# A change to a kernel

A Trainium2 kernel in Tile. Each change is traced through the code before it is run; then its result is given, and at the end why.

## The inputs

From the reference program:

~~~python
kernel_name = 'mk_gps_d1_gnn_r8_d37a01'
~~~

The reference program's inputs, by name, type and shape:

~~~text
x: float32 [6250, 256]
src: int32 [100000]
dst: int32 [100000]
L0_gnn_W_w: float32 [256, 256]
L0_gnn_W_b: float32 [256]
L0_gnn_a_w: float32 [512]
L0_gnn_a_b: float32 [1]
L0_mix_Wq: float32 [256, 256]
L0_mix_Wkv: float32 [512, 256]
L0_mix_Wproj: float32 [256, 256]
L0_mix_bproj: float32 [256]
L0_ffn_router_w: float32 [8, 256]
L0_ffn_w1: float32 [8, 256, 256]
L0_ffn_b1: float32 [8, 256]
L0_ffn_w2: float32 [8, 256, 256]
L0_ffn_b2: float32 [8, 256]
~~~

## The kernel

This version passes the check below. Parts that the changes do not touch are left out, as marked.

~~~python
import struct
from contextlib import ExitStack
import concourse.bass as bass
import concourse.tile as tile
from concourse import mybir
from concourse.masks import make_identity
from concourse._compat import with_exitstack
F32 = mybir.dt.float32
F16 = mybir.dt.float16
BF16 = mybir.dt.bfloat16
I32 = mybir.dt.int32
I16 = mybir.dt.int16
# ... lines 13 to 15 left out
AX = mybir.AxisListType
PSUM = bass.MemoryType.PSUM
DRAM = bass.MemoryType.DRAM
P = 128
N = 6250
D = 256
E = 100000
H = 8
NX = 8
NT = (N + P - 1) // P
NP = NT * P
CH = 17
CAP = CH * P
SLOTS = P * 1024
KB = 0x3C000000
PADSRC = 7000
RW = 516
RF = RW // 2
GR = 4
TILE_GROUPS = [list(range(g, min(g + GR, NT))) for g in range(0, NT, GR)]
def bits_to_float(b):
    return struct.unpack("<f", struct.pack("<I", b))[0]
def rows_of(t):
    return min(P, N - t * P)
@with_exitstack
def gps_kernel(ctx: ExitStack, tc: tile.TileContext, x, src, dst, W_w, W_b, a_w, a_b,
               Wq, Wkv, Wproj, bproj, router_w, w1, b1, w2, b2, out):
    nc = tc.nc
    V, S, G, T, SP = nc.vector, nc.scalar, nc.gpsimd, nc.tensor, nc.sync
    cpool = ctx.enter_context(tc.tile_pool(name="const", bufs=1))
    dpool = ctx.enter_context(tc.tile_pool(name="dram", bufs=1, space=DRAM))
    def const(shape, dt, name):
        return cpool.tile(shape, dt, name=name, tag=name)
    table = dpool.tile([NP, RF], F32, name="table")
    keys_d = dpool.tile([SLOTS], I32, name="keys_d")
    srcs_d = dpool.tile([SLOTS], I16, name="srcs_d")
    x2p_d = [dpool.tile([len(g) * P, D], F32, name=f"x2p_d{i}") for i, g in enumerate(TILE_GROUPS)]
    ident = const([P, P], F32, "ident")
    make_identity(nc, ident)
    ident16 = const([P, P], F16, "ident16")
    V.tensor_copy(ident16, ident)
    ones = const([P, P], F32, "ones")
    V.memset(ones, 1.0)
    ones16 = const([P, P], F16, "ones16")
    V.memset(ones16, 1.0)
    mhalf = const([P, GR], F32, "mhalf")
    V.memset(mhalf, -0.5)
    iota_sc = const([P, P, CH], F16, "iota_sc")
    G.iota(iota_sc, pattern=[[1, P], [0, CH]], base=0, channel_multiplier=0,
           allow_small_or_imprecise_dtypes=True)
    nid = const([P, NT], F32, "nid")
    G.iota(nid, pattern=[[P, NT]], base=0, channel_multiplier=1,
           allow_small_or_imprecise_dtypes=True)
    frd = const([P, NT, 2], F32, "frd")
    frm = const([P, NT, 4], BF16, "frm")
    st_i = const([1, NT + 1], I32, "st_i")
    shift = const([P, 1], F32, "shift")
    w1h = const([P, 2, NX, D], F16, "w1h")
    w1l = const([P, 2, NX, D], F16, "w1l")
    w2h = const([P, 2, NX, D], F16, "w2h")
    w2l = const([P, 2, NX, D], F16, "w2l")
    rwh = const([P, 2, NX], F16, "rwh")
    rwl = const([P, 2, NX], F16, "rwl")
    b1t = const([P, 2, NX], F32, "b1t")
    b2s = const([3 * NX, D], F16, "b2s")
    def split(hi, lo, v):
        S.copy(hi, v)
        V.tensor_tensor(lo, v, hi, op=ALU.subtract)
    with ExitStack() as pro:
        wp = pro.enter_context(tc.tile_pool(name="pro", bufs=1))
        rp = pro.enter_context(tc.tile_pool(name="prot", bufs=2))
        srt_ps = pro.enter_context(tc.tile_pool(name="srtp", bufs=1, space=PSUM))
        pps = pro.enter_context(tc.tile_pool(name="pps", bufs=1, space=PSUM))
        sI = wp.tile([125, 800], I32, name="sI")
        SP.dma_start(out=sI, in_=src.rearrange("(p c) -> p c", p=125))
        dI = wp.tile([125, 800], I32, name="dI")
        S.dma_start(out=dI, in_=dst.rearrange("(p c) -> p c", p=125))
        K0 = wp.tile([P, 1024], F32, name="K0")
        G.memset(K0, bits_to_float(KB | (PADSRC << 13)))
        V.tensor_scalar(sI, sI, 13, KB, op0=ALU.logical_shift_left, op1=ALU.bitwise_or)
        V.tensor_tensor(K0[:125, :800].bitcast(I32), sI, dI, op=ALU.bitwise_or)
        def load_T(dst_h, dst_l, w, rows):
            for r in range(0, rows, P):
                wt = rp.tile([P, D], F32, name="wt", tag="xn")
                SP.dma_start(out=wt, in_=w[r:r + P, :])
                for kc in range(2):
                    p = pps.tile([P, 512], F32, name="p_wt", tag="xt")
                    T.transpose(p[:, :P], wt[:, kc * P:(kc + 1) * P], ident)
                    if dst_l is None:
                        S.copy(dst_h[:, kc, r:r + P], p[:, :P])
                    else:
                        split(dst_h[:, kc, r:r + P], dst_l[:, kc, r:r + P], p[:, :P])
# ... lines 108 to 111 left out
        SP.dma_start(out=we[:, :, :D], in_=W_w.rearrange("(k p) o -> p k o", p=P))
        acol = wp.tile([P, 4], F32, name="acol")
        with nc.allow_non_contiguous_dma(reason="a_w by column"):
            SP.dma_start(out=acol, in_=a_w.rearrange("(j p) -> p j", p=P))
        wwt = wp.tile([P, 2, D], F32, name="wwt")
        load_T_tmp = wwt
        for r in range(2):
            for kc in range(2):
                p = pps.tile([P, 512], F32, name="p_wt", tag="xt")
                T.transpose(p[:, :P], we[:, r, kc * P:(kc + 1) * P], ident)
                S.copy(load_T_tmp[:, kc, r * P:(r + 1) * P], p[:, :P])
        for r in range(2):
            p = pps.tile([P, 512], F32, name="p_wt", tag="xt")
            for kc in range(2):
                T.matmul(p[:, :2], wwt[:, kc, r * P:(r + 1) * P], acol[:, kc::2],
                         start=(kc == 0), stop=(kc == 1))
            S.copy(we[:, r, D:], p[:, :2])
        split(weh, wel, we)
        be = wp.tile([1, NW], F32, name="be")
        SP.dma_start(out=be[:, :D], in_=W_b[None, :])
        bcol = wp.tile([P, 2], F32, name="bcol")
        ab = wp.tile([1, 1], F32, name="ab")
        with nc.allow_non_contiguous_dma(reason="bias by column"):
            SP.dma_start(out=bcol, in_=W_b.rearrange("(k p) -> p k", p=P))
            SP.dma_start(out=ab, in_=a_b[None, :])
        p = pps.tile([P, 512], F32, name="p_wt", tag="xt")
        for kc in range(2):
            T.matmul(p[0:1, :2], bcol[:, kc:kc + 1], acol[:, kc::2], start=(kc == 0), stop=(kc == 1))
        S.copy(be[:, D:], p[0:1, :2])
        V.tensor_tensor(be[:, D + 1:], be[:, D + 1:], ab, op=ALU.add)
        def bias_rows(b, w, name):
# ... lines 143 to 145 left out
            SP.dma_start(out=two[0:1, :], in_=hl[:, 0, :])
            SP.dma_start(out=two[1:2, :], in_=hl[:, 1, :])
# ... lines 148 to 158 left out
        SP.dma_start(out=bp, in_=bproj[None, :])
        bp2 = bias_rows(bp, D, "bp2")
        xT = wp.tile([P, 4, NP], F16, name="xT")
        def load_x(g):
            xt = rp.tile([P, GR, D], F32, name="xt", tag="big")
            full = [t for t in g if rows_of(t) == P]
            if full:
                n = len(full)
                SP.dma_start(out=xt[:, :n, :],
                             in_=x[full[0] * P:(full[0] + n) * P, :].rearrange("(n p) d -> p n d", p=P))
            for i, t in enumerate(g):
                r = rows_of(t)
                if r < P:
                    G.memset(xt[:, i, :], 0.0)
                    SP.dma_start(out=xt[:r, i, :], in_=x[t * P:t * P + r, :])
            return xt
        def mm3(ps, lh, w_h, w_l, last):
            k = 0
            for kc in range(2):
                for a, b in ((lh[kc], w_h), (lh[2 + kc], w_h), (lh[kc], w_l)):
                    T.matmul(ps, a, b[:, kc, :], start=(k == 0), stop=(k == 5 and last))
                    k += 1
        def elu_exp(ps):
            neg_ = rp.tile([P, D], F32, name="eneg")
            S.activation(neg_, ps, AF.Relu, scale=-1.0)
            e_ = rp.tile([P, D], F32, name="eexp")
            S.activation(e_, neg_, AF.Exp, scale=-1.0)
            return e_
        ctx_ps = pps.tile([P, 512], F32, name="ctx_ps", tag="ctx")
        def project(g):
            xt = load_x(g)
            n = len(g)
            st = rp.tile([P, GR, 6], F32, name="bst")
            mv = rp.tile([P, GR, 2], F32, name="bmv")
            rstd = rp.tile([P, GR], F32, name="rstd")
            nmr = rp.tile([P, GR], F32, name="nmr")
            for i in range(n):
                V.bn_stats(st[:, i, :], xt[:, i, :])
                V.bn_aggr(mv[:, i, :], st[:, i, :])
            G.tensor_scalar(rstd[:, :n], mv[:, :n, 1], 1e-5, None, op0=ALU.add)
            G.tensor_tensor(rstd[:, :n], rstd[:, :n], mhalf[:, :n], op=ALU.pow)
            G.tensor_tensor(nmr[:, :n], mv[:, :n, 0], rstd[:, :n], op=ALU.mult)
            G.tensor_scalar(nmr[:, :n], nmr[:, :n], -1.0, None, op0=ALU.mult)
            rt32 = rp.tile([P, GR, RF], F32, name="rt32")
            rt = rt32.bitcast(F16)
            G.memset(rt[:, :, D:D + 2], 1.0)
            for i, t in enumerate(g):
                c0 = t * P
                r = rows_of(t)
                xn = rp.tile([P, D], F32, name="xn", tag="xn")
                S.activation(xn, xt[:, i, :], AF.Identity, scale=rstd[:, i:i + 1], bias=nmr[:, i:i + 1])
                cat = rp.tile([P, 2, D], F16, name="cat", tag="cat")
                S.activation(cat[:, 0, :], xt[:, i, :], AF.Identity, scale=rstd[:, i:i + 1], bias=nmr[:, i:i + 1])
                G.tensor_tensor(cat[:, 1, :], xn, cat[:, 0, :], op=ALU.subtract)
                SP.dma_start(out=xT[:, :, c0:c0 + P], in_=cat.rearrange("p a d -> p (a d)"), transpose=True)
                lh = [xT[:, j, c0:c0 + P] for j in range(4)]
                pw = pps.tile([P, 512], F32, name="p_wh", tag="wh")
                mm3(pw[:, :NW], lh, weh, wel, False)
                T.matmul(pw[:, :NW], ones16[0:2, :], be2, start=False, stop=True)
                w32 = rp.tile([P, NW], F32, name="w32")
                S.copy(w32, pw[:, :NW])
                S.copy(rt[:, i, :D], pw[:, :D])
                G.tensor_tensor(rt[:, i, D + 4:RW], w32[:, :D], rt[:, i, :D], op=ALU.subtract)
                G.tensor_copy(frd[:, t, :], w32[:, D:])
                G.tensor_copy(rt32[:, i, P + 1:P + 2], w32[:, D:D + 1])
# ... lines 224 to 227 left out
                V.scalar_tensor_tensor(k1, pk[:, :D], 0.0, ek, op0=ALU.max, op1=ALU.add)
                v1 = rp.tile([P, D], F32, name="v1", tag="v1")
                S.copy(v1, pk[:, D:])
                for hh in range(2):
                    cs = slice(hh * P, (hh + 1) * P)
                    T.matmul(ctx_ps[:, cs], v1[:r, cs], k1[:r, cs], start=(t == 0 and hh == 0), stop=False)
                T.matmul(ctx_ps[:, 2 * P:2 * P + D], ones[:r, :], k1[:r, :], start=False, stop=(t == NT - 1))
            SP.dma_start(out=table[g[0] * P:(g[0] + n) * P, :].rearrange("(n p) w -> p n w", p=P),
                         in_=rt32[:, :n, :])
        for g in TILE_GROUPS:
            project(g)
        for dh, dl, w in ((w1h, w1l, w1), (w2h, w2l, w2)):
            for e in range(0, NX, 2):
                ws = rp.tile([P, 2, 2, D], F32, name="ws", tag="big")
                for kc in range(2):
                    SP.dma_start(out=ws[:, kc, :, :], in_=w[e:e + 2, kc * P:(kc + 1) * P, :].rearrange("e p f -> p e f"))
                G.tensor_copy(dh[:, :, e:e + 2, :], ws)
                G.tensor_tensor(dl[:, :, e:e + 2, :], ws, dh[:, :, e:e + 2, :], op=ALU.subtract)
        rws = wp.tile([NX, D], F32, name="rws")
        SP.dma_start(out=rws, in_=router_w)
        for kc in range(2):
            p = pps.tile([P, 512], F32, name="p_wt", tag="xt")
            T.transpose(p[:, :NX], rws[:, kc * P:(kc + 1) * P], ident[:NX, :NX])
            split(rwh[:, kc, :], rwl[:, kc, :], p[:, :NX])
        with nc.allow_non_contiguous_dma(reason="b1 by column"):
            for kc in range(2):
                SP.dma_start(out=b1t[:, kc, :], in_=b1[:, kc * P:(kc + 1) * P].rearrange("e p -> p e"))
        b2f = wp.tile([3 * NX, D], F32, name="b2f")
        for j in range(3):
            SP.dma_start(out=b2f[j * NX:(j + 1) * NX, :], in_=b2)
        b2h = wp.tile([3 * NX, D], F16, name="b2h")
        S.copy(b2h, b2f)
        b2l = wp.tile([3 * NX, D], F16, name="b2l")
        V.tensor_tensor(b2l, b2f, b2h, op=ALU.subtract)
        SP.dma_start(out=b2s[0:2 * NX, :], in_=b2h[0:2 * NX, :])
        SP.dma_start(out=b2s[2 * NX:, :], in_=b2l[2 * NX:, :])
        ksum = wp.tile([P, D], F32, name="ksum")
        S.copy(ksum, ctx_ps[:, 2 * P:])
        rks = wp.tile([P, D], F32, name="rks")
        V.tensor_scalar(rks, ksum, 1e-30, None, op0=ALU.max)
        V.reciprocal(rks, rks)
        ctxT = wp.tile([P, 2, P], F32, name="ctxT")
        G.memset(ctxT, 0.0)
        for hh in range(2):
            for j in range(4):
                b = slice(j * 32, (j + 1) * 32)
                c = slice(hh * P + j * 32, hh * P + (j + 1) * 32)
                V.tensor_tensor(ctxT[b, hh, b], ctx_ps[b, c], rks[b, c], op=ALU.mult)
        mph = wp.tile([P, 2, D], F16, name="mph")
        mpl = wp.tile([P, 2, D], F16, name="mpl")
        for hh in range(2):
            p = pps.tile([P, 512], F32, name="p_wt", tag="xt")
            T.matmul(p[:, :D], ctxT[:, hh, :], wpt[:, hh, :], start=True, stop=True)
            split(mph[:, hh, :], mpl[:, hh, :], p[:, :D])
        def mix(gi, g):
            n = len(g)
            xt = load_x(g)
            x2 = rp.tile([P, GR, D], F32, name="x2s")
            den = rp.tile([P, GR, H], F32, name="den")
            qks = []
            for i, t in enumerate(g):
# ... lines 289 to 293 left out
                V.scalar_tensor_tensor(q1, pq[:, :D], 0.0, eq, op0=ALU.max, op1=ALU.add)
                qk = rp.tile([P, D], F32, name="qk", bufs=GR)
                G.tensor_tensor(qk, q1, ksum, op=ALU.mult)
                V.tensor_reduce(den[:, i, :], qk.rearrange("p (h d) -> p h d", h=H), axis=AX.X, op=ALU.add)
                qks.append(qk)
            V.tensor_scalar(den[:, :n, :], den[:, :n, :], 1e-6, None, op0=ALU.max)
            V.reciprocal(den[:, :n, :], den[:, :n, :])
            for i, t in enumerate(g):
                q2 = rp.tile([P, D], F32, name="q2", tag="k1")
                G.tensor_tensor(q2.rearrange("p (h d) -> p h d", h=H), qks[i].rearrange("p (h d) -> p h d", h=H),
                                den[:, i, :].unsqueeze(2).to_broadcast([P, H, D // H]), op=ALU.mult)
                cat = rp.tile([P, 2, D], F16, name="cat", tag="cat")
                S.copy(cat[:, 0, :], q2)
                G.tensor_tensor(cat[:, 1, :], q2, cat[:, 0, :], op=ALU.subtract)
                qT = rp.tile([P, 4, P], F16, name="qT")
                SP.dma_start(out=qT, in_=cat.rearrange("p a d -> p (a d)"), transpose=True)
                po = pps.tile([P, 512], F32, name="p_o", tag="wh")
                mm3(po[:, :D], [qT[:, j, :] for j in range(4)], mph, mpl, False)
                T.matmul(po[:, :D], ones16[0:2, :], bp2, start=False, stop=True)
                V.tensor_tensor(x2[:, i, :], po[:, :D], xt[:, i, :], op=ALU.add)
            SP.dma_start(out=x2p_d[gi].rearrange("(n p) d -> p n d", p=P), in_=x2[:, :n, :])
        for gi, g in enumerate(TILE_GROUPS):
            mix(gi, g)
        with tc.high_priority():
            sgi = wp.tile([P, 8], I32, name="sgi")
            sg = wp.tile([P, 10], F32, name="sg")
            ip = wp.tile([P, 1], I32, name="ip")
            G.iota(ip, pattern=[[0, 1]], base=0, channel_multiplier=1)
            for c in range(7):
                V.tensor_scalar(sgi[:, c:c + 1], ip, c, 3, op0=ALU.logical_shift_right, op1=ALU.bitwise_and)
            V.tensor_scalar(sgi[:, 7:8], ip, 1, None, op0=ALU.bitwise_and)
            V.tensor_copy(sg[:, 0:8], sgi)
            V.tensor_scalar(sg[:, 0:7], sg[:, 0:7], -1.5, None, op0=ALU.add)
            V.tensor_tensor(sg[:, 0:7], sg[:, 0:7], sg[:, 0:7], op=ALU.mult)
            V.tensor_scalar(sg[:, 0:7], sg[:, 0:7], 1.0, None, op0=ALU.is_gt)
            V.tensor_scalar(sg[:, 0:7], sg[:, 0:7], 2.0, -1.0, op0=ALU.mult, op1=ALU.add)
            V.tensor_scalar(sg[:, 8:9], sg[:, 7:8], -2.0, 1.0, op0=ALU.mult, op1=ALU.add)
            V.tensor_scalar(sg[:, 9:10], sg[:, 7:8], 2.0, -1.0, op0=ALU.mult, op1=ALU.add)
            def neg(v, s=-1.0):
                V.tensor_scalar(v, v, s, None, op0=ALU.mult)
            def stage(d, s_, w, in_psum):
                sv = s_.rearrange("p (g two s) -> p g two s", two=2, s=w)
                dv = d.rearrange("p (g two s) -> p g two s", two=2, s=w)
                hi = sv[:, :, 1, :]
                if in_psum:
                    up = rp.tile([P, 512], F32, name="srtu")
                    uv = up.rearrange("p (g s) -> p g s", s=w)
                    S.copy(uv, hi)
                    hi = uv
                V.tensor_tensor(dv[:, :, 0, :], sv[:, :, 0, :], hi, op=ALU.min)
                V.tensor_tensor(dv[:, :, 1, :], sv[:, :, 0, :], hi, op=ALU.max)
            def swap_layout(s_):
                ps = srt_ps.tile([P, 1024], F32, name="srtp", tag="srtp")
                for j in range(8):
                    T.transpose(ps[:, j * P:(j + 1) * P], s_[:, j * P:(j + 1) * P], ident)
                return ps
            cur = rp.tile([P, 1024], F32, name="srt")
            V.tensor_copy(cur, K0)
            for k in range(1, 18):
                b = 1 << (k - 1)
                ps = False
                if k == 1:
                    neg(cur.rearrange("p (g two s) -> p g two s", two=2, s=2)[:, :, 1, :])
                elif k <= 9:
                    neg(cur.rearrange("p (g s) -> p g s", s=4 * b)[:, :, b:3 * b])
                elif k == 10:
                    neg(cur[:, :512], sg[:, 8:9])
                    neg(cur[:, 512:], sg[:, 9:10])
                else:
                    neg(cur, sg[:, k - 11:k - 10])
                if k >= 11:
                    w = 1 << (k - 11)
                    cur = swap_layout(cur)
                    ps = True
                    while w >= 1:
                        d = rp.tile([P, 1024], F32, name="srt")
                        stage(d, cur, w, ps)
                        cur, ps = d, False
                        w //= 2
                    cur = swap_layout(cur)
                    ps = True
                w = 1 << (min(k, 10) - 1)
                while w >= 1:
                    d = rp.tile([P, 1024], F32, name="srt")
                    stage(d, cur, w, ps)
                    cur, ps = d, False
                    w //= 2
            SP.dma_start(out=keys_d.rearrange("(p c) -> p c", p=P), in_=cur.bitcast(I32))
            s32 = wp.tile([P, 1024], I32, name="s32")
            V.tensor_scalar(s32, cur.bitcast(I32), 13, 0x1FFF, op0=ALU.logical_shift_right, op1=ALU.bitwise_and)
            s16 = wp.tile([P, 1024], I16, name="s16")
            V.tensor_copy(s16, s32)
            SP.dma_start(out=srcs_d.rearrange("(p c) -> p c", p=P), in_=s16)
        cnt = wp.tile([P, NT + 1], F32, name="cnt")
        negb = wp.tile([P, NT + 1], F32, name="negb")
        for t in range(NT + 1):
            G.memset(negb[:, t:t + 1], -bits_to_float(KB | (t * P << 13)) if t == 0 else
                     -bits_to_float((KB | (t * P << 13)) - 1))
        for t in range(1, NT + 1):
            sgn = rp.tile([P, 800], BF16, name="sgn")
            S.activation(sgn[:125], K0[:125, :800], AF.Sign, bias=negb[:125, t:t + 1], scale=1.0,
                         accum_out=cnt[:125, t:t + 1])
        V.memset(cnt[:, 0:1], 800.0)
        cps = pps.tile([P, 512], F32, name="cps", tag="xt")
        T.matmul(cps[0:1, :NT + 1], ones[:125, 0:1], cnt[:125, :], start=True, stop=True)
        V.tensor_scalar(st_i, cps[0:1, :NT + 1], -0.5, 0.5 * E, op0=ALU.mult, op1=ALU.add)
        V.tensor_copy(frm[:, :, 0], frd[:, :, 1])
        fra = wp.tile([P, NT], F32, name="fra")
        V.tensor_tensor(fra, frd[:, :, 1], frm[:, :, 0], op=ALU.subtract)
        V.tensor_copy(frm[:, :, 1], fra)
        V.tensor_tensor(fra, fra, frm[:, :, 1], op=ALU.subtract)
        V.tensor_copy(frm[:, :, 2], fra)
        mn = wp.tile([P, 1], F32, name="mn")
        V.tensor_reduce(mn, frd[:, :, 0], axis=AX.X, op=ALU.min)
        p = pps.tile([P, 512], F32, name="p_wt", tag="xt")
        T.transpose(p[0:1, :P], mn, ident)
        mn1 = wp.tile([1, 1], F32, name="mn1")
        V.tensor_reduce(mn1, p[0:1, :P], axis=AX.X, op=ALU.min)
        V.tensor_scalar(mn1, mn1, -1.0, 1.0, op0=ALU.mult, op1=ALU.add)
        p = pps.tile([P, 512], F32, name="p_wt", tag="xt")
        T.matmul(p[:, 0:1], ones[0:1, :], mn1, start=True, stop=True)
        V.tensor_copy(shift, p[:, 0:1])
# ... lines 416 to 629 stand in the diff
def kernel(**inputs):
    import numpy as _np
    import concourse.bacc as _bacc
    import concourse.tile as _tile
    from concourse import mybir as _mybir
    from concourse.bass_utils import run_bass_kernel_spmd as _run
    nc = _bacc.Bacc("TRN2", target_bir_lowering=False, num_devices=1)
    arrays, args = {}, []
    for name in _INS:
        a = _np.ascontiguousarray(inputs[name])
        arrays[f"in_{name}_dram"] = a
        args.append(nc.dram_tensor(f"in_{name}_dram", a.shape, _mybir.dt.from_np(a.dtype), kind="ExternalInput").ap())
    for i, (shape, dtype) in enumerate(_OUTS):
        dt = _mybir.dt.from_np(_np.dtype(dtype))
        args.append(nc.dram_tensor(f"out_{i}_dram", shape, dt, kind="ExternalOutput").ap())
    with _tile.TileContext(nc) as tc:
        gps_kernel(tc, *args)
    r = _run(nc, [arrays], core_ids=[0])
    got = tuple(r.results[0][f"out_{i}_dram"] for i in range(len(_OUTS)))
    return got[0]
~~~

## The check

Each version is built for the chip and then run in the instruction-level simulator with its race detector on. The run must end, and the outputs must be finite and agree with the reference within bounds. A version can fail by a data race, a semaphore race, a deadlock, NaN or inf, wrong values, a read of memory that it has not written, or a refusal by the build. The simulator fills memory that was never written with NaN and refuses most reads of bytes that still belong to an earlier tile. Tile gives a tile its slot at its first write; tiles of one tag take their slots in the order in which the code first writes them, while other ready work may be reordered; a deadlock over slots is found when the kernel is built.

## Change 1, to the kernel above

~~~diff
--- before.py
+++ after.py
@@ -416,214 +416,409 @@
     gp = ctx.enter_context(tc.tile_pool(name="gp", bufs=3))
     mp = ctx.enter_context(tc.tile_pool(name="mp", bufs=2))
     ps1 = ctx.enter_context(tc.tile_pool(name="ps1", bufs=1, space=PSUM))
+    nid_e = const([P, NX], F32, "nid_e")
+    G.iota(nid_e, pattern=[[1, NX]], base=0, channel_multiplier=0, allow_small_or_imprecise_dtypes=True)
+    def row(v):
+        return v.unsqueeze(1).to_broadcast([P, P, CH])
+    A = {}
+    M = {}
+    def keys(t):
+        a = A[t] = {}
+        reg = SP.value_load(st_i[0:1, t:t + 1], min_val=0, max_val=E)
+        key = mp.tile([P, CH], I32, name="key", bufs=3)
+        SP.dma_start(out=key, in_=keys_d[bass.ds(reg, CAP)].rearrange("(p c) -> p c", p=P))
+        a["srow"] = mp.tile([P, CAP], I16, name="srow", bufs=2)
+        SP.dma_start(out=a["srow"], in_=srcs_d[bass.ds(reg, CAP)].partition_broadcast(P))
+        a["x2"] = mp.tile([P, D], F32, name="x2", bufs=4)
+        SP.dma_start(out=a["x2"], in_=x2p_d[t // GR][(t % GR) * P:(t % GR + 1) * P, :])
+        a["key"] = key
+    def index(t):
+        a = A[t]
+        a["di"] = mp.tile([P, CH], I32, name="di", bufs=3)
+        V.tensor_scalar(a["di"], a["key"], 0x1FFF, None, op0=ALU.bitwise_and)
+        si = mp.tile([P, CH], I32, name="si", bufs=2)
+        V.tensor_scalar(si, a["key"], 13, 0x1FFF, op0=ALU.logical_shift_right, op1=ALU.bitwise_and)
+        a["sl"] = mp.tile([P, CH], F16, name="sl", bufs=4)
+        V.tensor_scalar(a["sl"], si, float(-t * P), None, op0=ALU.add)
     def gather(t):
-        reg = SP.value_load(st_i[0:1, t:t + 1], min_val=0, max_val=E)
-        key = mp.tile([P, CH], I32, name="key", bufs=4)
-        SP.dma_start(out=key, in_=keys_d[bass.ds(reg, CAP)].rearrange("(p c) -> p c", p=P))
-        srow = mp.tile([P, CAP], I16, name="srow", bufs=2)
-        SP.dma_start(out=srow, in_=srcs_d[bass.ds(reg, CAP)].partition_broadcast(P))
-        di = mp.tile([P, CH], I32, name="di", bufs=4)
-        V.tensor_scalar(di, key, 0x1FFF, None, op0=ALU.bitwise_and)
-        si = mp.tile([P, CH], I32, name="si", bufs=4)
-        V.tensor_scalar(si, key, 13, 0x1FFF, op0=ALU.logical_shift_right, op1=ALU.bitwise_and)
-        sl = mp.tile([P, CH], F16, name="sl", bufs=4)
-        V.tensor_scalar(sl, si, float(-t * P), None, op0=ALU.add)
-        gt = gp.tile([P, CH, RF], F32, name="gt")
+        a = A[t]
+        a["g32"] = gp.tile([P, CH, RF], F32, name="gt")
+        a["gt"] = a["g32"].bitcast(F16)
+        a["fd"] = a["g32"][:, :, P + 1]
         for c in range(CH):
-            G.indirect_dma_start(out=gt[:, c, :], out_offset=None, in_=table[:, :],
-                                 in_offset=bass.IndirectOffsetOnAxis(ap=di[:, c:c + 1], axis=0))
-        return dict(srow=srow, sl=sl, gt=gt)
-    def attend(t, g):
-        g32, sl = g["gt"], g["sl"]
-        gt = g32.bitcast(F16)
-        row = lambda v: v.unsqueeze(1).to_broadcast([P, P, CH])
-        fd = g32[:, :, P + 1]
-        oh = mp.tile([P, P, CH], F16, name="oh")
-        V.tensor_tensor(oh, iota_sc, row(sl), op=ALU.is_equal)
-        st = mp.tile([P, CAP], BF16, name="st")
-        V.tensor_scalar(st, g["srow"], nid[:, t:t + 1], None, op0=ALU.is_equal)
+            G.indirect_dma_start(out=a["g32"][:, c, :], out_offset=None, in_=table[:, :],
+                                 in_offset=bass.IndirectOffsetOnAxis(ap=a["di"][:, c:c + 1], axis=0))
+    def one_hot(t):
+        a = A[t]
+        a["oh"] = mp.tile([P, P, CH], F16, name="oh")
+        V.tensor_tensor(a["oh"], iota_sc, row(a["sl"]), op=ALU.is_equal)
+        tick()
+        a["st"] = mp.tile([P, CAP], BF16, name="st")
+        V.tensor_scalar(a["st"], a["srow"], nid[:, t:t + 1], None, op0=ALU.is_equal)
+        tick()
+    def seg_max(t):
+        a = A[t]
         fp = mp.tile([P, CH], F16, name="fp")
-        V.tensor_scalar(fp, fd, shift, None, op0=ALU.add)
+        V.tensor_scalar(fp, a["fd"], shift, None, op0=ALU.add)
+        tick()
         mm = mp.tile([P, P, CH], F16, name="mm", bufs=1)
-        V.tensor_tensor(mm, oh, row(fp), op=ALU.mult)
+        V.tensor_tensor(mm, a["oh"], row(fp), op=ALU.mult)
+        tick()
         t8 = mp.tile([P, P, 8], F16, name="t8", bufs=1)
         V.tensor_tensor(t8, mm[:, :, 0:8], mm[:, :, 8:16], op=ALU.max)
+        tick()
         V.tensor_tensor(t8[:, :, 0:4], t8[:, :, 0:4], t8[:, :, 4:8], op=ALU.max)
+        tick()
         V.tensor_tensor(t8[:, :, 0:2], t8[:, :, 0:2], t8[:, :, 2:4], op=ALU.max)
-        tm = mp.tile([P, P], F16, name="tm")
+        tick()
+        tm = a["tm"] = mp.tile([P, P], F16, name="tm")
         V.tensor_tensor(tm.unsqueeze(2), t8[:, :, 0:1], t8[:, :, 1:2], op=ALU.max)
+        tick()
         V.tensor_tensor(tm.unsqueeze(2), tm.unsqueeze(2), mm[:, :, 16:17], op=ALU.max)
-        pm = ps1.tile([P, P], F16, name="pm", tag="sm")
-        T.transpose(pm, tm, ident16)
-        mx = mp.tile([P, 2], F32, name="mx")
-        V.tensor_reduce(mx[:, 0:1], pm, axis=AX.X, op=ALU.max)
-        V.tensor_scalar(mx[:, 0:1], mx[:, 0:1], shift, frd[:, t, 1:2], op0=ALU.subtract, op1=ALU.add)
-        V.scalar_tensor_tensor(frm[:, t, 3:4], mx[:, 0:1], 0.2, mx[:, 0:1], op0=ALU.mult, op1=ALU.max)
-        pl = ps1.tile([P, CH, 4], F32, name="pl", tag="pl")
+        tick()
+    def seg_max_T(t):
+        a = A[t]
+        a["pm"] = ps1.tile([P, P], F16, name="pm", tag="sm")
+        T.transpose(a["pm"], a["tm"], ident16)
+    def seg_shift(t):
+        a = A[t]
+        mx = mp.tile([P, 1], F32, name="mx")
+        V.tensor_reduce(mx, a["pm"], axis=AX.X, op=ALU.max)
+        V.tensor_scalar(mx, mx, shift, frd[:, t, 1:2], op0=ALU.subtract, op1=ALU.add)
+        V.scalar_tensor_tensor(frm[:, t, 3:4], mx, 0.2, mx, op0=ALU.mult, op1=ALU.max)
+    def lookup(t):
+        a = A[t]
+        a["pl"] = ps1.tile([P, CH, 4], F32, name="pl", tag="pl")
         for c in range(CH):
-            T.matmul(pl[:, c, :], st[:, c:CAP:CH], frm[:, t, :], start=True, stop=True)
+            T.matmul(a["pl"][:, c, :], a["st"][:, c:CAP:CH], frm[:, t, :], start=True, stop=True)
+    def score(t):
+        a = A[t]
         z = mp.tile([P, CH], F32, name="z")
-        z3 = mp.tile([P, CH], F32, name="z3")
-        V.tensor_reduce(z, pl[:, :, 0:3], axis=AX.X, op=ALU.add)
-        V.tensor_tensor(z, z, fd, op=ALU.add)
+        V.tensor_reduce(z, a["pl"][:, :, 0:3], axis=AX.X, op=ALU.add)
+        V.tensor_tensor(z, z, a["fd"], op=ALU.add)
         V.scalar_tensor_tensor(z, z, 0.2, z, op0=ALU.mult, op1=ALU.max)
-        V.tensor_tensor(z, z, pl[:, :, 3], op=ALU.subtract)
-        S.activation(z3, z, AF.Exp)
+        V.tensor_tensor(z, z, a["pl"][:, :, 3], op=ALU.subtract)
+        a["ez"] = mp.tile([P, CH], F32, name="ez")
+        S.activation(a["ez"], z, AF.Exp)
+    def weight(t):
+        a = A[t]
         wh = mp.tile([P, CH], F16, name="wh")
-        V.tensor_copy(wh, z3)
-        wl = mp.tile([P, CH], F16, name="wl")
-        V.tensor_tensor(wl, z3, wh, op=ALU.subtract)
-        ah = mp.tile([P, P, CH], F16, name="ah")
-        V.tensor_tensor(ah, oh, row(wh), op=ALU.mult)
-        al = mp.tile([P, P, CH], F16, name="al")
-        V.tensor_tensor(al, oh, row(wl), op=ALU.mult)
-        pg = ps1.tile([P, 512], F32, name="pg", tag="pg", bufs=1)
+        V.tensor_copy(wh, a["ez"])
+        wl = mp.tile([P, CH], F32, name="wl")
+        V.tensor_tensor(wl, a["ez"], wh, op=ALU.subtract)
+        a["ah"] = mp.tile([P, P, CH], F16, name="ah", bufs=1)
+        V.tensor_tensor(a["ah"], a["oh"], row(wh), op=ALU.mult)
+        a["al"] = mp.tile([P, P, CH], F16, name="al", bufs=1)
         for c in range(CH):
-            T.matmul(pg[:, :D + 1], ah[:, :, c], gt[:, c, :D + 1], start=(c == 0), stop=False)
-            T.matmul(pg[:, :D + 1], al[:, :, c], gt[:, c, :D + 1], start=False, stop=False)
-            T.matmul(pg[:, :D], ah[:, :, c], gt[:, c, D + 4:RW], start=False, stop=(c == CH - 1))
-        rd = mp.tile([P, 1], F32, name="rd")
-        V.tensor_scalar(rd, pg[:, D:D + 1], 1e-30, None, op0=ALU.max)
-        V.reciprocal(rd, rd)
-        hp = mp.tile([P, D], F32, name="hp")
-        S.activation(hp, pg[:, :D], AF.Relu, scale=rd)
-        return hp
+            S.activation(a["al"][:, :, c], a["oh"][:, :, c], AF.Copy, scale=wl[:, c:c + 1])
+    def aggregate(t):
+        a = A[t]
+        gt = a["gt"]
+        pg = a["pg"] = ps1.tile([P, 512], F32, name="pg", tag="pg")
+        for c in range(CH):
+            T.matmul(pg[:, :D + 1], a["ah"][:, :, c], gt[:, c, :D + 1], start=(c == 0), stop=False)
+            T.matmul(pg[:, :D], a["ah"][:, :, c], gt[:, c, D + 4:RW], start=False, stop=False)
+        for c in range(CH):
+            T.matmul(pg[:, :D + 1], a["al"][:, :, c], gt[:, c, :D + 1], start=False, stop=(c == CH - 1))
     def rsqrt(v):
         w = v.shape[-1]
         yi = mp.tile([P, w], I32, name="rq_i")
         V.tensor_scalar(yi, v.bitcast(I32), 1, None, op0=ALU.logical_shift_right)
+        yield
         V.tensor_scalar(yi, yi, -1.0, float(0x5F3759DF), op0=ALU.mult, op1=ALU.add)
+        yield
         y = mp.tile([P, w], F32, name="rq_y")
         q = mp.tile([P, w], F32, name="rq_q")
         cur = yi.bitcast(F32)
         for it in range(3):
             V.tensor_tensor(q, cur, cur, op=ALU.mult)
+            yield
             V.tensor_tensor(q, q, v, op=ALU.mult)
+            yield
             V.tensor_scalar(q, q, -0.5, 1.5, op0=ALU.mult, op1=ALU.add)
+            yield
             V.tensor_tensor(v if it == 2 else y, cur, q, op=ALU.mult)
+            yield
             cur = y
-    def moe_in(gi, g, hps):
-        n = len(g)
-        x2 = mp.tile([P, GR, D], F32, name="x2")
-        SP.dma_start(out=x2[:, :n, :], in_=x2p_d[gi].rearrange("(n p) d -> p n d", p=P))
-        bst = mp.tile([P, GR, 6], F32, name="bst2")
-        mv = mp.tile([P, GR, 2], F32, name="mv2")
-        rs = mp.tile([P, GR], F32, name="rs2")
-        nm = mp.tile([P, GR], F32, name="nm2")
-        r1 = mp.tile([P, GR], F32, name="r12")
-        acc = mp.tile([P, GR, D], F32, name="acc")
-        tT = mp.tile([P, 4, GR * P], F16, name="tT")
-        th, tl = tT[:, 0:2, :], tT[:, 2:4, :]
-        lg = mp.tile([P, GR, NX], F32, name="lg")
-        for i in range(n):
-            V.tensor_tensor(x2[:, i, :], x2[:, i, :], hps[i], op=ALU.add)
-            V.bn_stats(bst[:, i, :], x2[:, i, :])
-            V.bn_aggr(mv[:, i, :], bst[:, i, :])
-            V.tensor_scalar(rs[:, i:i + 1], mv[:, i, 1:2], 1e-5, None, op0=ALU.add)
-            rsqrt(rs[:, i:i + 1])
-            V.scalar_tensor_tensor(nm[:, i:i + 1], mv[:, i, 0:1], -1.0, rs[:, i:i + 1], op0=ALU.mult, op1=ALU.mult)
-            tt = mp.tile([P, D], F32, name="tt")
-            V.tensor_scalar(tt, x2[:, i, :], rs[:, i:i + 1], nm[:, i:i + 1], op0=ALU.mult, op1=ALU.add)
-            V.tensor_scalar(r1[:, i:i + 1], rs[:, i:i + 1], 1.0, None, op0=ALU.add)
-            V.tensor_scalar(acc[:, i, :], x2[:, i, :], r1[:, i:i + 1], nm[:, i:i + 1], op0=ALU.mult, op1=ALU.add)
-            cat = mp.tile([P, 2, D], F16, name="cat2")
-            S.activation(cat[:, 0, :], x2[:, i, :], AF.Identity, scale=rs[:, i:i + 1], bias=nm[:, i:i + 1])
-            V.tensor_tensor(cat[:, 1, :], tt, cat[:, 0, :], op=ALU.subtract)
-            SP.dma_start(out=tT[:, :, i * P:(i + 1) * P], in_=cat.rearrange("p a d -> p (a d)"), transpose=True)
-            pr = ps1.tile([P, NX], F32, name="pr", tag="sm")
-            k = 0
-            for kc in range(2):
-                for a, b in ((th, rwh), (tl, rwh), (th, rwl), (tl, rwl)):
-                    T.matmul(pr, a[:, kc, i * P:(i + 1) * P], b[:, kc, :], start=(k == 0), stop=(k == 7))
-                    k += 1
-            V.tensor_copy(lg[:, i, :], pr)
+    def head(t):
+        a = A[t]
+        rd = mp.tile([P, 1], F32, name="rd")
+        V.tensor_scalar(rd, a["pg"][:, D:D + 1], 1e-30, None, op0=ALU.max)
+        V.reciprocal(rd, rd)
+        a["hp"] = mp.tile([P, D], F32, name="hp")
+        S.activation(a["hp"], a["pg"][:, :D], AF.Relu, scale=rd)
+    def norm(t):
+        a = A[t]
+        b, i = where[t]
+        if i == 0:
+            n = len(BATCH[b])
+            M[b] = dict(acc=mp.tile([P, GR, D], F32, name="acc", bufs=3), tT=mp.tile([P, 4, GR * P], F16, name="tT", bufs=3),
+                        lg=mp.tile([P, GR, NX], F32, name="lg"), n=n)
+        m = M[b]
+        x2 = a["x2"]
+        bst = mp.tile([P, 6], F32, name="bst2")
+        mv = mp.tile([P, 2], F32, name="mv2")
+        rs = mp.tile([P, 1], F32, name="rs2")
+        nm = mp.tile([P, 1], F32, name="nm2")
+        r1 = mp.tile([P, 1], F32, name="r12")
+        V.tensor_tensor(x2, x2, a["hp"], op=ALU.add)
+        yield
+        V.bn_stats(bst, x2)
+        yield
+        V.bn_aggr(mv, bst)
+        yield
+        V.tensor_scalar(rs, mv[:, 1:2], 1e-5, None, op0=ALU.add)
+        yield
+        yield from rsqrt(rs)
+        V.scalar_tensor_tensor(nm, mv[:, 0:1], -1.0, rs, op0=ALU.mult, op1=ALU.mult)
+        yield
+        V.tensor_scalar(r1, rs, 1.0, None, op0=ALU.add)
+        yield
+        tt = mp.tile([P, D], F32, name="tt")
+        V.tensor_scalar(tt, x2, rs, nm, op0=ALU.mult, op1=ALU.add)
+        yield
+        cat = mp.tile([P, 2, D], F16, name="cat2")
+        S.activation(cat[:, 0, :], x2, AF.Identity, scale=rs, bias=nm)
+        V.tensor_scalar(m["acc"][:, i, :], x2, r1, nm, op0=ALU.mult, op1=ALU.add)
+        yield
+        V.tensor_tensor(cat[:, 1, :], tt, cat[:, 0, :], op=ALU.subtract)
+        yield
+        SP.dma_start(out=m["tT"][:, :, i * P:(i + 1) * P], in_=cat.rearrange("p a d -> p (a d)"), transpose=True)
+        del A[t]
+    def route(t):
+        b, i = where[t]
+        m = M[b]
+        tT = m["tT"]
+        pr = ps1.tile([P, NX], F32, name="pr", tag="sm")
+        k = 0
+        for kc in range(2):
+            for j, w in ((kc, rwh), (2 + kc, rwh), (kc, rwl), (2 + kc, rwl)):
+                T.matmul(pr, tT[:, j, i * P:(i + 1) * P], w[:, kc, :], start=(k == 0), stop=(k == 7))
+                k += 1
+        V.tensor_copy(m["lg"][:, i, :], pr)
+    def choose(b):
+        m = M[b]
+        n, lg, acc = m["n"], m["lg"], m["acc"]
         m8 = mp.tile([P, GR, 8], F32, name="m8")
         ix = mp.tile([P, GR, 8], U32, name="ix")
         for i in range(n):
             V.max(m8[:, i, :], lg[:, i, :])
+            yield
             V.max_index(ix[:, i, :], m8[:, i, :], lg[:, i, :])
+            yield
         ixf = mp.tile([P, GR, 2], F32, name="ixf")
         V.tensor_copy(ixf[:, :n, :], ix[:, :n, 0:2])
+        yield
         pe_ = mp.tile([P, GR, 8], F32, name="pe_")
         V.tensor_tensor(pe_[:, :n, :], m8[:, :n, :], m8[:, :n, 0:1].to_broadcast([P, n, 8]), op=ALU.subtract)
+        yield
+        yield "exp"
         S.activation(pe_[:, :n, :], pe_[:, :n, :], AF.Exp)
+        yield
         zs = mp.tile([P, GR, 2], F32, name="zs")
         V.tensor_reduce(zs[:, :n, 0], pe_[:, :n, :], axis=AX.X, op=ALU.add)
+        yield
         V.reciprocal(zs[:, :n, 0], zs[:, :n, 0])
+        yield
         pp = mp.tile([P, GR, 2], F32, name="pp")
         V.tensor_tensor(pp[:, :n, :], pe_[:, :n, 0:2], zs[:, :n, 0:1].to_broadcast([P, n, 2]), op=ALU.mult)
+        yield
         V.tensor_tensor(zs[:, :n, 1], pp[:, :n, 0], pp[:, :n, 1], op=ALU.add)
+        yield
         V.tensor_scalar(zs[:, :n, 1], zs[:, :n, 1], 1e-12, None, op0=ALU.max)
+        yield
         V.reciprocal(zs[:, :n, 1], zs[:, :n, 1])
+        yield
         V.tensor_tensor(pp[:, :n, :], pp[:, :n, :], zs[:, :n, 1:2].to_broadcast([P, n, 2]), op=ALU.mult)
-        cw = mp.tile([P, GR, NX], F32, name="cw")
+        yield
+        cw = m["cw"] = mp.tile([P, GR, NX], F32, name="cw", bufs=3)
         c2 = mp.tile([P, GR, NX], F32, name="c2")
         c3 = mp.tile([P, GR, 3, NX], F16, name="c3")
         for i in range(n):
             V.tensor_scalar(cw[:, i, :], nid_e, ixf[:, i, 0:1], pp[:, i, 0:1], op0=ALU.is_equal, op1=ALU.mult)
+            yield
             V.tensor_scalar(c2[:, i, :], nid_e, ixf[:, i, 1:2], pp[:, i, 1:2], op0=ALU.is_equal, op1=ALU.mult)
+            yield
         V.tensor_tensor(cw[:, :n, :], cw[:, :n, :], c2[:, :n, :], op=ALU.add)
+        yield
         V.tensor_copy(c3[:, :n, 0, :], cw[:, :n, :])
+        yield
         V.tensor_tensor(c3[:, :n, 1, :], cw[:, :n, :], c3[:, :n, 0, :], op=ALU.subtract)
+        yield
         V.tensor_copy(c3[:, :n, 2, :], c3[:, :n, 0, :])
-        for i in range(n):
+        yield
+        m["c3"] = c3
+    def bias2(b):
+        m = M[b]
+        for i in range(m["n"]):
             pc = ps1.tile([3 * NX, P], F16, name="pc", tag="sm")
-            T.transpose(pc, c3[:, i, :, :].rearrange("p a b -> p (a b)"), ident16)
+            T.transpose(pc, m["c3"][:, i, :, :].rearrange("p a b -> p (a b)"), ident16)
             cT = mp.tile([3 * NX, P], F16, name="cT")
             S.copy(cT, pc)
             pb = ps1.tile([P, D], F32, name="pb", tag="pt")
             T.matmul(pb, cT, b2s, start=True, stop=True)
-            V.tensor_tensor(acc[:, i, :], acc[:, i, :], pb, op=ALU.add)
-        return dict(acc=acc, th=th, tl=tl, cw=cw)
-    def moe(gi, g, m):
-        n = len(g)
-        w = n * P
-        acc, th, tl, cw = m["acc"], m["th"], m["tl"], m["cw"]
-        for e in range(NX):
-            hh_, hl_ = [], []
-            for f in range(2):
-                ph = ps1.tile([P, 512], F32, name="ph", tag="ph", bufs=2)
+            V.tensor_tensor(m["acc"][:, i, :], m["acc"][:, i, :], pb, op=ALU.add)
+    def ffn1(u):
+        u["hs"] = []
+        w = u["w"]
+        for f in range(2):
+            ph = ps1.tile([P, 512], F32, name="ph", tag="ph", bufs=2)
+            for b, e, o in u["parts"]:
+                tT = M[b]["tT"]
+                n = M[b]["n"] * P
                 k = 0
                 for kc in range(2):
-                    for a, b in ((w1h, th), (w1h, tl), (w1l, th)):
-                        T.matmul(ph[:, :w], a[:, kc, e, f * P:(f + 1) * P], b[:, kc, :w], start=(k == 0), stop=(k == 5))
+                    for wt_, j in ((w1h, kc), (w1h, 2 + kc), (w1l, kc)):
+                        T.matmul(ph[:, o:o + n], wt_[:, kc, e, f * P:(f + 1) * P], tT[:, j, :n],
+                                 start=(k == 0), stop=(k == 5))
                         k += 1
-                h32 = mp.tile([P, GR * P], F32, name="h32")
-                S.activation(h32[:, :w], ph[:, :w], AF.Gelu, bias=b1t[:, f, e:e + 1])
-                h16 = mp.tile([P, GR * P], F16, name="h16", bufs=4)
-                S.copy(h16[:, :w], h32[:, :w])
-                l16 = mp.tile([P, GR * P], F16, name="l16", bufs=4)
-                V.tensor_tensor(l16[:, :w], h32[:, :w], h16[:, :w], op=ALU.subtract)
-                hh_.append(h16)
-                hl_.append(l16)
-            for i in range(n):
-                c = slice(i * P, (i + 1) * P)
-                py = ps1.tile([P, D], F32, name="py", tag="py", bufs=2)
-                k = 0
-                for f in range(2):
-                    for a, b in ((hh_[f], w2h), (hl_[f], w2h), (hh_[f], w2l)):
-                        T.matmul(py, a[:, c], b[:, f, e, :], start=(k == 0), stop=(k == 5))
-                        k += 1
-                V.scalar_tensor_tensor(acc[:, i, :], py, cw[:, i, e:e + 1], acc[:, i, :], op0=ALU.mult, op1=ALU.add)
-        for i, t in enumerate(g):
-            r = rows_of(t)
-            SP.dma_start(out=out[t * P:t * P + r, :], in_=acc[:r, i, :])
-    nid_e = const([P, NX], F32, "nid_e")
-    G.iota(nid_e, pattern=[[1, NX]], base=0, channel_multiplier=0, allow_small_or_imprecise_dtypes=True)
-    LEAD = 2
-    pend = {t: gather(t) for t in range(LEAD)}
-    prev = None
-    for gi, g in enumerate(TILE_GROUPS):
-        hps = []
-        for t in g:
-            if t + LEAD < NT:
-                pend[t + LEAD] = gather(t + LEAD)
-            hps.append(attend(t, pend.pop(t)))
-        m = moe_in(gi, g, hps)
-        if prev is not None:
-            moe(*prev)
-        prev = (gi, g, m)
-    moe(*prev)
+            h32 = mp.tile([P, GR * P], F32, name="h32")
+            for b, e, o in u["parts"]:
+                n = M[b]["n"] * P
+                S.activation(h32[:, o:o + n], ph[:, o:o + n], AF.Gelu, bias=b1t[:, f, e:e + 1])
+            h16 = mp.tile([P, GR * P], F16, name="h16", bufs=4)
+            S.copy(h16[:, :w], h32[:, :w])
+            u["hs"].append((h32, h16))
+    def split_h(u):
+        w = u["w"]
+        u["ls"] = []
+        for h32, h16 in u["hs"]:
+            l16 = mp.tile([P, GR * P], F16, name="l16", bufs=4)
+            V.tensor_tensor(l16[:, :w], h32[:, :w], h16[:, :w], op=ALU.subtract)
+            tick()
+            u["ls"].append(l16)
+    def ffn2(u, lo, hi):
+        hs, ls = u["hs"], u["ls"]
+        for b, e, i, o in u["rows"][lo:hi]:
+            m = M[b]
+            c = slice(o, o + P)
+            py = ps1.tile([P, D], F32, name="py", tag="py", bufs=2)
+            k = 0
+            for f in range(2):
+                for h_, w in ((hs[f][1], w2h), (ls[f], w2h), (hs[f][1], w2l)):
+                    T.matmul(py, h_[:, c], w[:, f, e, :], start=(k == 0), stop=(k == 5))
+                    k += 1
+            acc = m["acc"]
+            V.scalar_tensor_tensor(acc[:, i, :], py, m["cw"][:, i, e:e + 1], acc[:, i, :], op0=ALU.mult, op1=ALU.add)
+            tick()
+            if e == NX - 1:
+                t = BATCH[b][i]
+                r = rows_of(t)
+                SP.dma_start(out=out[t * P:t * P + r, :], in_=acc[:r, i, :])
+    def take():
+        if not units:
+            return None
+        u = dict(parts=[], rows=[], w=0)
+        while units and u["w"] + M[units[0][0]]["n"] * P <= GR * P:
+            b, e = units.pop(0)
+            n = M[b]["n"]
+            u["parts"].append((b, e, u["w"]))
+            u["rows"] += [(b, e, i, u["w"] + i * P) for i in range(n)]
+            u["w"] += n * P
+        return u
+    sizes = [1, 2] + [4] * 11 + [1, 1]
+    BATCH = []
+    where = {}
+    for n in sizes:
+        t0 = sum(len(q) for q in BATCH)
+        BATCH.append(list(range(t0, t0 + n)))
+        for i in range(n):
+            where[t0 + i] = (len(BATCH) - 1, i)
+    assert sum(sizes) == NT
+    units = []
+    pend = None
+    chosen = None
+    chains = []
+    held = []
+    def tick(k=2):
+        for _ in range(k):
+            for c in list(chains):
+                r = next(c, "end")
+                if r == "end":
+                    chains.remove(c)
+                elif r == "exp":
+                    chains.remove(c)
+                    held.append(c)
+    def flush():
+        while chains:
+            tick()
+    def release():
+        chains.extend(held)
+        held.clear()
+    def ok(t):
+        return 0 <= t < NT
+    with tc.manual_schedule():
+        keys(0)
+        keys(1)
+        index(0)
+        index(1)
+        gather(0)
+        one_hot(0)
+        s_ = 0
+        while True:
+            s_ += 1
+            t = s_ - 1
+            h = t - 1
+            if t >= NT and h >= NT and not units and pend is None and chosen is None:
+                break
+            if ok(s_ + 1):
+                keys(s_ + 1)
+            if ok(s_):
+                gather(s_)
+            b_new, chosen = chosen, None
+            ua = take()
+            if b_new is not None:
+                units += [(b_new, e) for e in range(NX)]
+            ub = take()
+            up = pend
+            if ok(h):
+                head(h)
+                chains.append(norm(h))
+            if b_new is not None:
+                chains.append(choose(b_new))
+            if ua:
+                ffn1(ua)
+            if ok(t):
+                seg_max(t)
+                seg_max_T(t)
+            if ua:
+                split_h(ua)
+            if ok(t):
+                seg_shift(t)
+            if up:
+                ffn2(up, 0, 2)
+            if ok(t):
+                lookup(t)
+                score(t)
+            if b_new is not None:
+                while not held:
+                    tick(1)
+                release()
+                tick(1)
+            if up:
+                ffn2(up, 2, GR)
+            if ok(s_ + 1):
+                index(s_ + 1)
+            if ok(s_):
+                one_hot(s_)
+            if ok(t):
+                weight(t)
+            if ub:
+                ffn1(ub)
+                split_h(ub)
+            if ua:
+                ffn2(ua, 0, GR)
+            flush()
+            if b_new is not None:
+                bias2(b_new)
+            if ok(h):
+                route(h)
+                b, i = where[h]
+                if i == len(BATCH[b]) - 1:
+                    chosen = b
+            if ok(t):
+                aggregate(t)
+            pend = ub
 _INS = ["x", "src", "dst", "L0_gnn_W_w", "L0_gnn_W_b", "L0_gnn_a_w", "L0_gnn_a_b", "L0_mix_Wq", "L0_mix_Wkv",
         "L0_mix_Wproj", "L0_mix_bproj", "L0_ffn_router_w", "L0_ffn_w1", "L0_ffn_b1", "L0_ffn_w2", "L0_ffn_b2"]
 _OUTS = [((N, D), "float32")]
~~~

### Trace

1. The hunk, in order.
 - `nid_e` moves up. `gather` is split into `keys`, `index` and `gather`, with per-tile state in `A[t]`: `key` 3 slots, `srow` 2, `x2` 4 as [P, D], `di` 3, `si` 2, `sl` 4, `gt` 3.
 - `attend` becomes `one_hot`, `seg_max`, `seg_max_T`, `seg_shift`, `lookup`, `score`, `weight`, `aggregate` and `head`. `ah` and `al` get 1 slot, `wl` becomes F32, `al` is built on ScalarE, and the `pg` matmuls are reordered.
 - `rsqrt`, `norm` and `choose` become generators advanced by `tick`. `acc`, `tT` and `cw` have 3 slots, `lg` 2.
 - `moe` becomes `ffn1`, `split_h` and `ffn2` over packed units from `take`, with batches `[1, 2] + [4] * 11 + [1, 1]`.
 - The driver loop runs in `tc.manual_schedule()`. PSUM tags: `sm`, `pl`, `pg`, `pt` one bank each, `ph` and `py` two each.

2. Banks: 1+1+1+1+2+2 = 8, and PSUM has 8. The widest tile is [P, 512] F32 = 2048 bytes, one bank. `pps` and `srt_ps` belong to the closed `pro` stack. Space closes.

3. SBUF. Constants come to about 41 KB (four weights of 8192 bytes dominate). `gp` is 3 × 17544 = 52632. `mp`: `srow`, `oh`, `st` 8704 each; `mm`, `ah`, `al` 4352 each; `acc` and `tT` 12288 each; `h32`, `h16`, `l16`, `x2` 4096 each; the rest about 14 KB, near 94 KB in all. The total is near 187 KB, against about 208 KiB usable. It fits with margin.

4. Does any tile in written order need a slot whose old tile is read later? Trip s has t = s-1 and h = s-2.
 - `srow`: `keys(s + 1)` takes the slot of s-1, last read by `one_hot(s-1)` in trip s-1. In the prologue `one_hot(0)` precedes `keys(2)`.
 - `x2`: the slot of s-3; `norm(s-3)` ended by `flush()` in trip s-1.
 - `gt`: `gather(s)` takes s-3; `aggregate(s-3)` ran in trip s-2.
 - `oh`: `one_hot(s)` takes s-2, last read by `weight(s-2)` in trip s-1. `st(s)` takes s-2, read by `lookup(s-2)` in trip s-1.
 - `ah`, `al`: `weight(t)` follows `aggregate(t-1)`.
 - `pg`: `aggregate(t)` ends trip s; `head(t)` reads it early in s+1, before the next `aggregate`.
 - `sm`: `pm` is written in `seg_max_T` and read in `seg_shift`; only `split_h` and its ticks lie between, and the generators allocate no PSUM. `pc` and `pr` come after `flush()`.
 These all close.

5. The h tiles: is 4 slots enough for `h16` and `l16`? At trip start `up` holds 2 of each; `ua` takes 2 more. `ffn2(up, 2, GR)` stands before `ffn1(ub)`, so the last two are free then. `h32` has 2 slots: `split_h(ua)` precedes `ffn1(ub)`. Closed.

6. Batch lifetimes. Tiles: b0 = 0, b1 = 1–2, bk = 4k-5 to 4k-2 for k = 2..12, b13 = 47, b14 = 48. The sum is 3+44+2 = 49 = NT. A batch is appended to `units` one trip after its last `route`: b0 in trip 3, b1 in 5, bk in 4k+1, b13 in 50, b14 in 51.
 - Trip 3: `ua` none, `ub` = b0 e0–3. Trip 4: `ua` = b0 e4–7; `up` is finished first, then `ua`. b0 ends in trip 4.
 - b1: trips 5 to 7, two experts per unit, 256 columns each.
 - b2: e0 as `ub` in trip 9, e1/e2 in 10, e3/e4 in 11, e5/e6 in 12, e7 as `ua` in 13. In general bk ends in trip 4k+5.
 - `acc` of b(k+3) is first written in trip 4k+9, after 4k+5. The tight end: b11 ends with `ffn2(ua, 0, GR)` in trip 49; b14 starts its `acc` in trip 50. b10 ends in 45; b13 starts in 49.
 `tT` and `cw` follow the same counts: `cw` of b14 is made in trip 51. `lg` of b14 is written in trip 50 in the slot of b12, whose `choose` was flushed in 49. The slot deadlock suspicion closes.

7. The tail. Trips 50–52 take b12 e1..e6, trip 53 takes e7 and b13 e0–3, trip 54 b13 e4–7 and b14 e0–3, trip 55 b14 e4–7. Trip 56 meets the `break`. No unit or `chosen` batch is dropped, as trip 51 still has `chosen = 14`.

8. Are `cw` and `c3` set before use? `ub` may hold units of `b_new` in the very trip in which `choose` runs, but `ffn1` reads only `tT` and `n`, complete since `route`. Its `ffn2` comes next trip as `up`, after `flush()` and `bias2(b_new)`. `while not held: tick(1)` ends because `choose` must reach `yield "exp"`; `release()` returns it to `chains`, so `flush()` completes it. `norm` deletes `A[t]` only at its end, after `head`.

9. Does the out DMA leave before all experts are added? `up` precedes `ua`, and units are popped in order of e, so `e == NX - 1` is the last add to each row. `bias2` stands earlier still. For b12 e7 in trip 53 the same order holds.

10. Accumulation bits. In `ffn1` the parts share one `ph` bank, each with `start=(k == 0)`. The Trainium skill's PSUM page states that `first_mm` clears bits over the bank, not data, and that an open group there would be spoilt. Here part 1 has finished its six matmuls before part 2 starts, so its sums stay. In `pg` only the first matmul starts; it covers :D+1, the second :D, and all `al` matmuls :D+1 accumulate; the stop is on the last. All three products of the old code remain. `pl` keeps its 17 sequential one-matmul groups.

11. New operands. `S.activation(..., AF.Copy, scale=wl[:, c:c + 1])`: the ScalarE page allows a per-partition pointer scale; `wl` is F32 [P, CH] in SBUF, and `oh` and `al` are SBUF with an element step of 17 in the free dimension. `al[:, :, c]` is written for all 17 c, so no unwritten byte is read by the matmul. The value oh · wl, rounded to F16, equals the old product of F16 `wl`. `rsqrt(rs)` now gets a whole [P, 1] tile; `bitcast` on whole tiles already appears as `rt32.bitcast(F16)`.

12. Values at the edges. `x2p_d[t // GR]` for t = 48 is index 12, rows 0 to 127, and that buffer has 128 rows. The last tile stores `rows_of(48)` = 106 rows. `choose` slices with `:n` for batches of 1 and 2, and `ix` and `m8` are filled for those n. `frm[:, t, 3:4]` is written in `seg_shift` before `lookup`; columns 0–2 come from the prologue.

13. Order between engines. Within the manual block each read follows its write in the written order and each slot is freed earlier in that order, so waits following that order cannot close a cycle. Transposing DMAs come only from SP, one stream. Semaphores are left to the builder; no hand-written wait was added.

14. Weighing: no fault found. The riskiest new access is the first write of `acc` for b14 in trip 50, in the slot of b11; `ffn2(ua, 0, GR)` in trip 49 closes it. The remaining doubt is how the builder treats the Copy with a pointer scale and the manual block. The forecast is a pass.

Verdict before the run: it passes the check (chance of passing: 85 in 100).

### Result

The version passed the check.

## Why change 1 passed

A near version deadlocked:

~~~text
DeadlockException: Deadlock detected!
Tile py_23323 (needed by I-23324, InstMatmult from kernel.py::699) is waiting for a slot of tag 'py' (without tag= or offset=, a tile's tag is its name) of pool 'ps1' (bufs=2); all of that tag's slots are held by py_23303, py_23313.
Tile cw_23299 (needed by I-23302, InstTensorScalarPtr from kernel.py::638) is waiting for a slot of tag 'cw' (without tag= or offset=, a tile's tag is its name) of pool 'mp' (bufs=2); all of that tag's slots are held by cw_22853, cw_23129.
If the tiles on a line above must be live at the same time, raise bufs= for their tag or give some of them another tag.
  line 840, in kernel: with _tile.TileContext(nc) as tc:
~~~

From that version to this one:

~~~diff
--- before.py
+++ after.py
@@ -632,5 +632,5 @@
         V.tensor_tensor(pp[:, :n, :], pp[:, :n, :], zs[:, :n, 1:2].to_broadcast([P, n, 2]), op=ALU.mult)
         yield
-        cw = m["cw"] = mp.tile([P, GR, NX], F32, name="cw")
+        cw = m["cw"] = mp.tile([P, GR, NX], F32, name="cw", bufs=3)
         c2 = mp.tile([P, GR, NX], F32, name="c2")
         c3 = mp.tile([P, GR, 3, NX], F16, name="c3")
~~~

The place most easily broken is the slot count of `cw` at the end of the run. Batches of four are chosen four trips apart, so in the steady part only two `cw` tiles are live. The closing sizes `[1, 1]` change that: `choose` runs for the last full batch in trip 49, and for the two single-tile batches in trips 50 and 51. The full batch is read by `ffn2` until trip 53 and the first single until trip 54. When trip 51 writes the third `cw`, two are still to be read. `bufs=3` gives it the slot of the batch that ended in trip 49.

With two slots, the message shows `cw_23299` waiting on `cw_22853` and `cw_23129`, likely those two batches. The tick count puts that write at the end of `split_h(ub)`, just before `ffn2(ua, 0, GR)`. The stuck `V.tensor_scalar(cw[:, i, :], ...)` then precedes the `V.scalar_tensor_tensor` lines that free `py`, so `py_23323` waits behind `py_23303` and `py_23313`. Its rule comes from the message and the code: live tiles of one tag need as many slots. The order on VectorE is inferred from `tc.manual_schedule()`; the message does not print it.

On a chip. No chip run of this version is shown, and a pass in the simulator leaves that open.

The trace in hindsight. The forecast was right. Step 6 decided it, with trip counts that agree on recount: the batch before the last full one ends in trip 49, and the last `cw` is made in trip 51, so three slots suffice. Step 14 named `acc` as the riskiest access; the near run shows that `cw` needed its third slot just as much, and step 6 had covered `cw` in one sentence without counting its three live tiles. Step 13 rested on an assumption about the builder's manual order. The pass settles the build doubts of step 14 over the pointer-scaled Copy and the manual block, for the simulator only.

To carry over. When batches are software-pipelined and the last ones are smaller, count the live tiles of each per-batch tag in the final trips, where batches are chosen faster than their units are consumed, and compare with `bufs`.
